# A change to a kernel

A Trainium2 kernel in raw Bass. Each change is traced through the code before it is run; then its result is given, and at the end why.

## The inputs

The reference program's inputs, by name, type and shape:

~~~text
L0_attn_x: float32 [8, 512, 128]
L0_attn_wavelengths: float32 [128]
L0_attn_phase_bias: float32 [128]
L0_attn_Wq: float32 [128, 128]
L0_attn_bq: float32 [128]
L0_attn_Wk: float32 [128, 128]
L0_attn_bk: float32 [128]
L0_attn_Wv: float32 [128, 128]
L0_attn_bv: float32 [128]
L0_attn_Wo: float32 [128, 128]
L0_attn_bo: float32 [128]
L0_ffn_gate_w: float32 [8, 128]
L0_ffn_expert_w: float32 [8, 128, 128]
L1_attn_W_in: float32 [128, 512]
L1_attn_K_conv: float32 [4, 1, 256]
L1_attn_b_conv: float32 [256]
L1_attn_W_x: float32 [128, 96]
L1_attn_W_dt: float32 [64, 256]
L1_attn_b_dt: float32 [256]
L1_attn_A_log: float32 [256, 16]
L1_attn_D: float32 [256]
L1_attn_W_out: float32 [256, 128]
L1_attn_b_out: float32 [128]
L1_ffn_sim_matrix: float32 [128, 16]
L1_ffn_gates: float32 [16]
L1_ffn_q_proj: float32 [16, 128, 64]
L1_ffn_k_proj: float32 [16, 128, 64]
L1_ffn_v_proj: float32 [16, 128, 64]
L1_ffn_o_proj: float32 [16, 64, 128]
~~~

## The kernel

This version passes the check below. Parts that the changes do not touch are left out, as marked.

~~~python
from contextlib import ExitStack
import math
import numpy as np
import concourse.bass as bass
from concourse import mybir
F32 = mybir.dt.float32
BF16 = mybir.dt.bfloat16
ALU = mybir.AluOpType
ACT = mybir.ActivationFunctionType
AX = mybir.AxisListType.X
P = 128
NB = 8
L = 512
NT = L // P
E1 = 8
E2 = 16
HD = 64
NS = 16
DI = 256
NH = DI // P
DR = 64
W3 = 96
EPS = 1e-5
TINY = 1e-24
LOW = -3.0e38
ROUND = 1.5 * 2.0 ** 23
TURN = float(np.nextafter(np.float32(2 * math.pi), np.float32(0)))
HEAD = 64
RING = 4
LINKS_FFN, LINKS_ATT, LINKS_MIX, LINKS_SCAN = 26, 12, 40, 22
def seen(count):
    return count + HEAD
PAIRS = E2 // 2
def experts_at(r, b):
    base = 2 * NB * E1 + r * NB * (E2 + PAIRS)
    return base if isinstance(b, int) and b == 0 else b * (E2 + PAIRS) + (base - PAIRS)
def pairs_at(r, b):
    after = experts_at(r, b + 1) + E2
    return after - E2 if isinstance(b, int) and b == NB - 1 else after
def step(steps, slot, at):
    if slot in at:
        next(steps, None)
def finish(steps):
    for _ in steps:
        pass
def overlapped(eng, front, main, chain=None, links=0):
    finish(front(0, 0))
    with eng.Fori(0, NB // 2 - 1) as i:
        if chain:
            chain.enter(i, 2 * links)
        for par in range(2):
            main(2 * i + par, par, front(2 * i + (par + 1), 1 - par))
        if chain:
            chain.leave(NB // 2 - 1, 2 * links)
    main(NB - 2, 0, front(NB - 1, 1))
    main(NB - 1, 1, iter(()))
def overlapped3(eng, front, experts, back, chain=None, links=0):
    finish(front(0, 0))
    experts(0, 0, iter(()), front(1, 1))
    with eng.Fori(0, NB // 2 - 1) as i:
        if chain:
            chain.enter(i, 2 * links)
        for k in range(2):
            par = (k + 1) % 2
            experts(2 * i + (k + 1), par, back(2 * i + k, 1 - par), front(2 * i + (k + 2), 1 - par))
        if chain:
            chain.leave(NB // 2 - 1, 2 * links)
    experts(NB - 1, 1, back(NB - 2, 0), iter(()))
    finish(back(NB - 1, 1))
class Chain:
    def __init__(self, eng, sem):
        self.eng, self.sem, self.before, self.inside, self.done = eng, sem, 0, 0, 0
    def link(self, instruction):
        instruction.then_inc(self.sem, 1)
        self.done += 1
        self.eng.wait_ge(self.sem, self.before + self.inside + self.done)
    def enter(self, i, links):
        self.before, self.done = self.before + self.done, 0
        self.inside = i * links
    def leave(self, times, links):
        assert self.done == links, (self.done, links)
        self.before, self.inside, self.done = self.before + times * links, 0, 0
def macaron(nc, x, wl, phase, WqT, bq, WkT, bk, Wv, bv, WoT, bo, gateT, expT, W_in, K_conv, b_conv, W_x,
            W_dt, b_dt, A_log, D, W_out, b_out, sim, gates, wqkv, wo2, out):
    with ExitStack() as ctx:
        def sb(name, shape, dt=F32):
            return ctx.enter_context(nc.sbuf_tensor(name, shape, dt))
        progress = []
        def sem(name):
            s = ctx.enter_context(nc.semaphore(name))
            progress.append(s)
            return s
        def plain(name):
            return ctx.enter_context(nc.semaphore(name))
# ... lines 95 to 116 left out
        sig = sb("sig", [P, E2])
        wqkv_sb = sb("wqkv_sb", [P, E2, 3 * HD])
        wo2_sb = sb("wo2_sb", [P, E2 // 2, P])
        win_sb = sb("win_sb", [P, 2 * DI])
        wx_sb = sb("wx_sb", [P, DR + 2 * NS])
        wdt_sb = sb("wdt_sb", [DR, DI])
        wout_sb = sb("wout_sb", [P, NH, P])
        kc = sb("kc", [P, NH, 4])
        bcv = sb("bcv", [P, NH])
        bdt = sb("bdt", [P, NH])
        dhalf = sb("dhalf", [P, NH])
        A = sb("A", [P, NH, NS])
        bout_row = sb("bout_row", [P, P])
        stats = sb("stats", [P, NT * 6])
        mv = sb("mv", [P, NT, 2])
        ve = sb("ve", [P, NT])
        rstd = sb("rstd", [P, NT])
        nsq = sb("nsq", [P, NT])
        invn = sb("invn", [P, NT])
        xn = sb("xn", [P, NT, P])
        xnT = [sb(f"xnT{i}", [P, L]) for i in range(2)]
        lg, eq, pos, oh1, oh2, wts, rem = (sb(n, [P, NT, E2]) for n in ("lg", "eq", "pos", "oh1", "oh2", "wts", "rem"))
        m1, m2, p1, den, anyon = (sb(n, [P, NT]) for n in ("m1", "m2", "p1", "den", "anyon"))
        ex = sb("ex", [P, NT, E2])
        w3 = sb("w3", [P, NT, W3], BF16)
        wT3 = [sb(f"wT3{i}", [W3, L], BF16) for i in range(2)]
        xe = [sb(f"xe{i}", [P, L]) for i in range(RING)]
        both = sb("both", [P, 16, L])
        trn = [both[:, i, :] for i in range(2)]
        whole = [both[:, 2 + i, :] for i in range(2)]
        frac = both[:, 4:8, :]
        feat = both[:, 8:12, :]
        PT = both[:, 12:16, :]
        vext = sb("vext", [P, NT, P + 2])
        rden = sb("rden", [P, NT])
        qk_sb = sb("qk_sb", [P, NT, P])
        v2 = sb("v2", [P, NT, 2, HD])
        qT = sb("qT", [HD, L])
        kT = sb("kT", [HD, L])
        smax = sb("smax", [P, NT])
        nmax = sb("nmax", [P, NT])
        dens = sb("dens", [P, NT])
        prob = [sb(f"prob{i}", [P, L]) for i in range(2)]
        prT = [sb(f"prT{i}", [P, L]) for i in range(2)]
        at2 = sb("at2", [P, L])
        upad = sb("upad", [P, NH, L + 4])
        cv = sb("cv", [P, NH, L])
        th = sb("th", [P, NH, L])
        u2 = [sb(f"u2{i}", [P, NH, L]) for i in range(2)]
        thr = sb("thr", [P, NH, L])
        g2 = [sb(f"g2{i}", [P, NH, L]) for i in range(2)]
        dlt = sb("dlt", [DR, L])
        az = sb("az", [P, NH, L])
        ez = sb("ez", [P, NH, L])
        lz = sb("lz", [P, NH, L])
        dt_ = [sb(f"dt{i}", [P, NH, L]) for i in range(2)]
        du = [sb(f"du{i}", [P, NH, L]) for i in range(2)]
        bc_f = sb("bc_f", [P, NT, 32])
        bc_r = sb("bc_r", [P, NT, 32])
        bc3 = sb("bc3", [P, NT, W3], BF16)
        bcT3 = [sb(f"bcT3{i}", [W3, L], BF16) for i in range(2)]
        Bs = [sb(f"Bs{i}", [P, L]) for i in range(2)]
        dA = [both[:, i, :] for i in range(RING)]
        dB = [both[:, RING + i, :] for i in range(RING)]
        hs = [sb(f"hs{i}", [P, L]) for i in range(RING)]
        hc = [both[:, 2 * RING + i, :] for i in range(RING)]
        yt = both[:, 12:14, :]
        yg = both[:, 14:16, :]
        xb = xe[0]
        bank = [ctx.enter_context(nc.psum_tensor(f"bank{i}", [P, L], F32)) for i in range(8)]
        x_in = plain("x_in")
        w_in = plain("w_in")
        set_pool, set_dve, set_pe, set_act = (plain(n) for n in ("set_pool", "set_dve", "set_pe", "set_act"))
        chain_dve = plain("chain_dve")
        chain_pool = plain("chain_pool")
        layer_done = plain("layer_done")
        stored = plain("stored")
        ln_var = sem("ln_var")
        ln_rstd = sem("ln_rstd")
        xn_made = sem("xn_made")
        xT_ps = sem("xT_ps")
        xT_sb = sem("xT_sb")
        nsq_made = sem("nsq_made")
        invn_made = sem("invn_made")
        lg_ps = sem("lg_ps")
        w3_made = sem("w3_made")
        wT_ps = sem("wT_ps")
        wT_sb = sem("wT_sb")
        bc_ps = sem("bc_ps")
        xe_made = sem("xe_made")
        xe_used = sem("xe_used")
        acc_ps = sem("acc_ps")
        acc_used = sem("acc_used")
        ex_in = sem("ex_in")
        ex_out = sem("ex_out")
        qk_ps, turn_used, frac_made, feat_made, v_ps, v_made, s_ps, p_made = (
            sem(n) for n in ("qk_ps", "turn_used", "frac_made", "feat_made", "v_ps", "v_made", "s_ps", "p_made"))
        qkv_sb, qkT_ps, qkT_sb, sc_ps, nmax_made, prob_made, pT_ps, pT_sb, at_ps, at_sb = (
            sem(n) for n in ("qkv_sb", "qkT_ps", "qkT_sb", "sc_ps", "nmax_made", "prob_made", "pT_ps", "pT_sb", "at_ps", "at_sb"))
        pj_ps, pj_used, u_sb, conv_made, th_made, thr_made, gates_made, ln_made, delta_made, bc_rows_ps, bc3_made, \
            bcT_ps, bcT_sb, B_ps, B_sb, C_ps, dA_made, dB_made, h_made, hc_made, hc_used, yg_made, cv_free, dlt_sb, ez_used = (
                sem(n) for n in ("pj_ps", "pj_used", "u_sb", "conv_made", "th_made", "thr_made", "gates_made",
                                 "ln_made", "delta_made", "bc_rows_ps", "bc3_made", "bcT_ps", "bcT_sb", "B_ps", "B_sb",
                                 "C_ps", "dA_made", "dB_made", "h_made", "hc_made", "hc_used", "yg_made", "cv_free",
                                 "dlt_sb", "ez_used"))
        loads = [
            (wq_sb[:], WqT), (wk_sb[:], WkT), (wv_sb[:], Wv), (wo_sb[:], WoT),
            (cols[:, 0:1], wl.unsqueeze(1)), (cols[:, 1:2], phase.unsqueeze(1)), (cols[:, 2:3], bq.unsqueeze(1)),
            (cols[:, 3:4], bk.unsqueeze(1)), (cols[:, 4:5], bv.unsqueeze(1)),
            (bo_row[:], bo.unsqueeze(0).to_broadcast([P, P])),
            (bout_row[:], b_out.unsqueeze(0).to_broadcast([P, P])),
            (sig[:], gates.unsqueeze(0).to_broadcast([P, E2])),
            (gate_sb[:], gateT), (exp_sb[:], expT), (sim_sb[:], sim), (wqkv_sb[:], wqkv), (wo2_sb[:], wo2),
            (win_sb[:], W_in), (wx_sb[:], W_x), (wdt_sb[:], W_dt),
            (wout_sb[:], W_out.rearrange("(h p) c -> p h c", p=P)),
            (kc[:], K_conv),
            (bcv[:], b_conv.rearrange("(h p) -> p h", p=P)), (bdt[:], b_dt.rearrange("(h p) -> p h", p=P)),
            (dhalf[:], D.rearrange("(h p) -> p h", p=P)), (A[:], A_log.rearrange("(h p) n -> p h n", p=P)),
        ]
        LOADED = 16 * len(loads)
        xr = x.rearrange("b (j p) c -> b p j c", p=P)
        outr = out.rearrange("b (j p) c -> b p j c", p=P)
        def tile(b, j):
            return xs[:, bass.ds(b * L + j * P, P)]
        def seq(b):
            return xs[:, bass.ds(b * L, L)]
        def layer_end(eng, k):
            eng.drain().then_inc(layer_done, 1)
            eng.wait_ge(layer_done, 4 * (k + 1))
        block = ctx.enter_context(nc.Block())
        @block.sync
        def _(sp):
            for s in progress:
                sp.sem_inc(s, HEAD)
            with nc.allow_non_contiguous_dma(reason="small vectors, one element to a partition"):
                for b in range(NB):
                    sp.dma_start(xs[:, b * L:(b + 1) * L].rearrange("p (j c) -> p j c", j=NT), xr[b]).then_inc(x_in, 16)
                    if b == 0:
                        for dst, src in loads:
                            sp.dma_start(dst, src).then_inc(w_in, 16)
            for b in range(NB):
                sp.wait_ge(acc_used, seen(5 * NB + b + 1))
                sp.dma_start(outr[b], xs[:, b * L:(b + 1) * L].rearrange("p (j c) -> p j c", j=NT)).then_inc(stored, 16)
            sp.wait_ge(stored, 16 * NB)
        @block.gpsimd
        def _(pool):
            chain = Chain(pool, chain_pool)
            chain.link(pool.memset(ident[:], 0.0))
            pool.affine_select(out=ident[:], in_=ident[:], compare_op=ALU.not_equal, fill=1.0, base=0,
                               pattern=[[-1, P]], channel_multiplier=1).then_inc(set_pool, 1)
            pool.memset(ones[:], 1.0).then_inc(set_pool, 1)
            pool.memset(half_neg[:], -0.5).then_inc(set_pool, 1)
            chain.link(pool.memset(causal[:], 0.0))
            pool.affine_select(out=causal[:], in_=causal[:], compare_op=ALU.is_ge, fill=LOW, base=0,
                               pattern=[[-1, P]], channel_multiplier=1).then_inc(set_pool, 1)
            chain.link(pool.memset(pick32[:], 0.0))
            for part in range(3):
                chain.link(pool.affine_select(out=pick32[:], in_=pick32[:], compare_op=ALU.not_equal, fill=1.0,
                                              base=-32 * part, pattern=[[-1, 32]], channel_multiplier=1))
            pool.iota(rev[:], pattern=[[0, NT], [-1, E2]], base=E2, channel_multiplier=0,
                      allow_small_or_imprecise_dtypes=True).then_inc(set_pool, 1)
            for m in (upad[:, :, 0:1], upad[:, :, L + 1:L + 4], w3[:], bc3[:]):
                chain.link(pool.memset(m, 0.0))
            pool.memset(vext[:, :, P:P + 2], 1.0).then_inc(set_pool, 1)
            pool.wait_ge(set_dve, 3)
            pool.wait_ge(set_pool, 6)
            pool.tensor_tensor(simn[:], simq[:], half_neg[:], ALU.pow).then_inc(set_pool, 1)
            layer_end(pool, 0)
            def rstd_of(g):
                pool.wait_ge(ln_var, seen(g + 1))
                pool.tensor_tensor(rstd[:], ve[:], half_neg[:, 0:NT], ALU.pow).then_inc(ln_rstd, 1)
            def invn_of(n):
                pool.wait_ge(nsq_made, seen(n + 1))
                pool.tensor_tensor(invn[:], nsq[:], half_neg[:, 0:NT], ALU.pow).then_inc(invn_made, 1)
            def norms(layer):
                with pool.Fori(0, NB) as b:
                    rstd_of(layer * NB + b)
                    if layer in (3, 5):
                        invn_of((layer // 4) * NB + b)
            def scan(layer):
                def front(b, par):
                    rstd_of(layer * NB + b)
                    yield
                def main(b, par, ahead):
                    pool.wait_ge(gates_made, seen(NH * (b + 1)))
                    for s in range(NS):
                        pool.wait_ge(B_sb, seen(b * NS + s + 1))
                        for h in range(NH):
                            k = NH * s + h
                            pool.wait_ge(h_made, seen(b * NS * NH + k + 1 - RING))
                            pool.tensor_tensor(dB[k % RING], du[par][:, h, :], Bs[s % 2][:], ALU.mult).then_inc(dB_made, 1)
                        step(ahead, s, (0,))
                overlapped(pool, front, main)
            for layer in range(6):
                if layer == 4:
                    scan(layer)
                else:
                    norms(layer)
                layer_end(pool, layer + 1)
        @block.scalar
        def _(act):
            act.wait_ge(w_in, LOADED)
            act.activation(sig[:], sig[:], ACT.Exp, scale=-1.0).then_inc(set_act, 1)
            act.activation(A[:], A[:], ACT.Exp).then_inc(set_act, 1)
            act.wait_ge(set_pe, 1)
            act.activation(wvo[:], bank[0][:, 0:P], ACT.Copy).then_inc(set_act, 1)
            layer_end(act, 0)
            def xT_copy(g, par, reader=None, count=None):
                act.wait_ge(xT_ps, seen(g + 1))
                if reader is not None:
                    act.wait_ge(reader, seen(count))
                act.activation(xnT[par][:], bank[0][:], ACT.Copy).then_inc(xT_sb, 1)
            def wT_copy(n, par, spreads):
                act.wait_ge(wT_ps, seen(n + 1))
                act.wait_ge(bc_ps, seen(spreads))
                act.activation(wT3[par][:], bank[1][0:W3, 0:L // 2].bitcast(BF16), ACT.Copy).then_inc(wT_sb, 1)
            def ffn(layer, r):
                with act.Fori(0, NB // 2) as i:
                    for par in range(2):
                        b = 2 * i + par
                        n = r * NB + b
                        xT_copy(layer * NB + b, par, xe_made, (n - 1) * E1)
                        act.wait_ge(ex_in, seen(n + 1))
                        act.activation(ex[:, :, 0], m2[:], ACT.Exp).then_inc(ex_out, 1)
                        wT_copy(n, par, (n - 1) * E1)
            def attention(layer):
                def front(b, par):
                    xT_copy(layer * NB + b, par, v_ps, b - 1)
                    yield
                    act.wait_ge(s_ps, seen(NT * b))
                    for k in range(4):
                        act.wait_ge(frac_made, seen(4 * b + k + 1))
                        act.activation(feat[:, k, :], frac[:, k, :], ACT.Sin, scale=TURN).then_inc(feat_made, 1)
                    yield
                def main(b, par, ahead):
                    act.wait_ge(acc_ps, seen(b))
                    for k in range(NT):
                        act.wait_ge(s_ps, seen(NT * b + k + 1))
                        act.activation(PT[:, k, :], bank[2 + k % 2][:], ACT.Exp, scale=1.0 / math.sqrt(P)).then_inc(p_made, 1)
                        step(ahead, k, (0,))
                    finish(ahead)
                overlapped(act, front, main)
            def routed(layer, r):
                def front(b, par):
                    n = r * NB + b
                    if isinstance(b, int) and b < 2:
                        xT_copy(layer * NB + b, par)
                    else:
                        xT_copy(layer * NB + b, par, xe_made, experts_at(r, b - 1) + 1)
                    act.wait_ge(ex_in, seen(2 * NB + n + 1))
                    act.activation(ex[:], lg[:], ACT.Exp).then_inc(ex_out, 1)
                    yield
                    wT_copy(2 * NB + n, par, experts_at(r, 0) if isinstance(b, int) and b < 2 else pairs_at(r, b - 2) + PAIRS)
                    yield
                def back(b, par):
                    n = r * NB + b
                    act.wait_ge(qkT_ps, seen(n + 1))
                    act.activation(qT[:], bank[0][0:HD, :], ACT.Copy).then_inc(qkT_sb, 1)
                    act.activation(kT[:], bank[0][HD:P, :], ACT.Copy).then_inc(qkT_sb, 1)
                    for t in range(NT):
                        w = (t + 1) * P
                        act.wait_ge(nmax_made, seen(NT * n + t + 1))
                        act.wait_ge(pT_ps, seen(NT * n + t - 1))
                        act.activation(prob[t % 2][:, 0:w], bank[6][:, 0:w], ACT.Exp, bias=nmax[:, t:t + 1],
                                       scale=HD ** -0.5, accum_out=dens[:, t:t + 1]).then_inc(prob_made, 1)
                        act.wait_ge(pT_ps, seen(NT * n + t + 1))
                        act.wait_ge(at_ps, seen(NT * n + t - 1))
                        act.activation(prT[t % 2][:, 0:w], bank[0][:, 0:w], ACT.Copy).then_inc(pT_sb, 1)
                    act.wait_ge(at_ps, seen(NT * (n + 1)))
                    act.activation(at2[:], bank[7][:], ACT.Copy).then_inc(at_sb, 1)
                    yield
                def experts(b, par, behind, ahead):
                    finish(behind)
                    next(ahead, None)
                    act.wait_ge(xe_used, seen(experts_at(r, b) + E2))
                    for h in range(2):
                        qkv = bank[4 + h][:, 0:2 * 3 * HD].rearrange("p (j c) -> p j c", j=2)
                        act.activation(qk_sb[:, 2 * h:2 * h + 2, :], qkv[:, :, 0:P], ACT.Copy).then_inc(qkv_sb, 1)
                        for d in range(2):
                            act.activation(v2[:, 2 * h:2 * h + 2, d, :], qkv[:, :, P:3 * HD], ACT.Copy).then_inc(qkv_sb, 1)
                    finish(ahead)
                overlapped3(act, front, experts, back)
            def scan(layer):
                def front(b, par):
                    xT_copy(layer * NB + b, par, pj_ps, 7 * (b - 2) + 5)
                    yield
                    U = 7 * b
                    for h in range(NH):
                        act.wait_ge(pj_ps, seen(U + h + 1))
                        act.wait_ge(conv_made, seen(NH * b - 1 + h))
                        act.activation(upad[:, h, 1:L + 1], bank[7][:], ACT.Copy).then_inc(pj_used, 1)
                        yield
                    act.wait_ge(gates_made, seen(NH * b))
                    for h in range(NH):
                        act.wait_ge(pj_ps, seen(U + 2 + h + 1))
                        act.activation(thr[:, h, :], bank[7][:], ACT.Tanh, scale=0.5).then_inc(thr_made, 1)
                        yield
                    for h in range(NH):
                        act.wait_ge(conv_made, seen(NH * b + h + 1))
                        act.activation(th[:, h, :], cv[:, h, :], ACT.Tanh, scale=0.5).then_inc(th_made, 1)
                        if h == 0:
                            yield
                            act.wait_ge(pj_ps, seen(U + 5))
                            act.activation(dlt[:], bank[7][0:DR, :], ACT.Copy).then_inc(pj_used, 1)
                        yield
                    act.wait_ge(bcT_ps, seen(b + 1))
                    act.activation(bcT3[par][:], bank[1][0:W3, 0:L // 2].bitcast(BF16), ACT.Copy).then_inc(bcT_sb, 1)
                    yield
                    for h in range(NH):
                        act.wait_ge(pj_ps, seen(U + 5 + h + 1))
                        act.activation(az[:, h, :], bank[7][:], ACT.Abs, bias=bdt[:, h:h + 1]).then_inc(ez_used, 1)
                        act.wait_ge(ez_used, seen(4 * b + 2 * h + 1))
                        act.activation(ez[:, h, :], az[:, h, :], ACT.Exp, scale=-1.0).then_inc(ez_used, 1)
                        yield
                    act.wait_ge(ez_used, seen(4 * b + 4))
                    for h in range(NH):
                        act.activation(lz[:, h, :], ez[:, h, :], ACT.Ln, bias=1.0).then_inc(ln_made, 1)
                    yield
                def main(b, par, ahead):
                    act.wait_ge(gates_made, seen(NH * (b + 1)))
                    for s in range(NS):
                        act.wait_ge(B_ps, seen(b * NS + s + 1))
                        act.wait_ge(dB_made, seen(NH * (b * NS + s - 1)))
                        act.activation(Bs[s % 2][:], bank[2][:], ACT.Copy).then_inc(B_sb, 1)
                        for h in range(NH):
                            k = NH * s + h
                            act.wait_ge(h_made, seen(b * NS * NH + k + 1 - RING))
                            act.activation(dA[k % RING], dt_[par][:, h, :], ACT.Exp, scale=A[:, h, s:s + 1]).then_inc(dA_made, 1)
                        step(ahead, s, (2, 3, 4, 5, 7, 8, 9, 10, 11, 12, 13, 14))
                    finish(ahead)
                overlapped(act, front, main)
            for layer, work in enumerate((lambda: ffn(0, 0), lambda: attention(1), lambda: ffn(2, 1),
                                          lambda: routed(3, 0), lambda: scan(4), lambda: routed(5, 1))):
                work()
                layer_end(act, layer + 1)
        @block.tensor
        def _(pe):
            pe.wait_ge(w_in, LOADED)
            pe.matmul(bank[0][:, 0:P], wv_sb[:], wo_sb[:], start=True, stop=True).then_inc(set_pe, 1)
            pe.wait_ge(set_dve, 2)
            pe.matmul(bank[1][:, 0:P], bv_wide[:], wo_sb[:], start=True, stop=True).then_inc(set_pe, 1)
            pe.wait_ge(set_pool, 2)
            pe.matmul(bank[2][:, 0:E2], ones[:], simq[:], start=True, stop=True).then_inc(set_pe, 1)
            layer_end(pe, 0)
            def xT(g):
                pe.wait_ge(xT_sb, seen(g))
                for j in range(NT):
                    pe.wait_ge(xn_made, seen(NT * g + j + 1))
                    m = pe.transpose(bank[0][:, j * P:(j + 1) * P], xn[:, j, :], ident[:])
                m.then_inc(xT_ps, 1)
            def logits(g, n, par, w, e):
                pe.wait_ge(xT_sb, seen(g + 1))
                pe.wait_ge(wT_sb, seen(n))
                for j in range(NT):
                    m = pe.matmul(bank[1][:, j * e:(j + 1) * e], xnT[par][:, j * P:(j + 1) * P], w[:, 0:e], start=True, stop=True)
                m.then_inc(lg_ps, 1)
            def transpose3(parts, ready, count, done):
                pe.wait_ge(ready, count)
                rows = bank[1][0:W3, 0:L // 2].bitcast(BF16)
                for j in range(NT):
                    m = pe.transpose(rows[:, j * P:(j + 1) * P], parts[:, j, :], identb[:])
                m.then_inc(done, 1)
            def experts(first, count, spread3, weight, banks, width, selector, beside):
                def bc(e):
                    pe.wait_ge(xe_made, seen(first + e - 1))
                    pe.matmul(bank[2 + e % 2][:], selector(e), spread3[:], start=True, stop=True).then_inc(bc_ps, 1)
                per = NT // len(banks)
                bc(0)
                for e in range(count):
                    if e + 1 < count:
                        bc(e + 1)
                    pe.wait_ge(xe_made, seen(first + e + 1))
                    for j in range(NT):
                        m = pe.matmul(banks[j // per][:, (j % per) * width:(j % per + 1) * width],
                                      xe[e % RING][:, j * P:(j + 1) * P], weight[:, e, :],
                                      start=(e == 0 and j % per == 0), stop=(e == count - 1 and j % per == per - 1))
                    m.then_inc(xe_used, 1)
                    beside(e)
            def routing(g, n, par, w, e):
                xT(g)
                yield
                logits(g, n, par, w, e)
                yield
                transpose3(w3, w3_made, seen(n + 1), wT_ps)
                yield
            def ffn(layer, r):
                def front(b, par):
                    return routing(layer * NB + b, r * NB + b, par, gate_sb, E1)
                def main(b, par, ahead):
                    n = r * NB + b
                    pe.wait_ge(wT_sb, seen(n + 1))
                    pe.wait_ge(acc_used, seen(layer * NB + b - 1))
                    experts(n * E1, E1, wT3[par], exp_sb, [bank[7 - par]], P, lambda e: pick[:, e, :],
                            lambda e: step(ahead, e, (2, 4)))
                    finish(ahead)
                overlapped(pe, front, main)
# ... lines 513 to 527 left out
                def main(b, par, ahead):
                    for k in range(NT):
                        pe.wait_ge(feat_made, seen(4 * b + 4))
                        pe.wait_ge(p_made, seen(NT * b + k - 1))
                        for c in range(2):
                            m = pe.matmul(bank[2 + k % 2][:], feat[:, 2 + c, k * P:(k + 1) * P], feat[:, c, :],
                                          start=(c == 0), stop=(c == 1))
                        m.then_inc(s_ps, 1)
                        step(ahead, k, (0, 1))
                    pe.wait_ge(acc_used, seen(layer * NB + b))
                    pe.wait_ge(v_made, seen(b + 1))
                    for k in range(NT):
                        pe.wait_ge(p_made, seen(NT * b + k + 1))
                        for j in range(NT):
                            m = pe.matmul(bank[(7, 1)[j // 2]][:, (j % 2) * (P + 2):(j % 2 + 1) * (P + 2)],
                                          PT[:, k, j * P:(j + 1) * P], vext[:, k, :],
                                          start=(k == 0 and j % 2 == 0), stop=(k == NT - 1 and j % 2 == 1))
                    m.then_inc(acc_ps, 1)
                    finish(ahead)
                overlapped(pe, front, main)
            def routed(layer, r):
                def front(b, par):
                    n = r * NB + b
                    if not (isinstance(b, int) and b < 2):
                        pe.wait_ge(pT_sb, seen(NT * (n - 1)))
                    yield from routing(layer * NB + b, 2 * NB + n, par, simn, E2)
                def back(b, par):
# ... lines 555 to 562 left out
                    def scores(t):
                        pe.wait_ge(prob_made, seen(NT * n + t))
                        s = bank[6]
                        q = qT[:, t * P:(t + 1) * P]
                        pe.matmul(s[:, t * P:(t + 1) * P], q, kT[:, t * P:(t + 1) * P], start=True, stop=False)
                        m = pe.matmul(s[:, t * P:(t + 1) * P], identb[:], causal[:], start=False, stop=True)
                        if t:
                            m = pe.matmul(s[:, 0:t * P], q, kT[:, 0:t * P], start=True, stop=True)
                        m.then_inc(sc_ps, 1)
# ... lines 572 to 574 left out
                    for t in range(NT):
                        pe.wait_ge(prob_made, seen(NT * n + t + 1))
                        pe.wait_ge(pT_sb, seen(NT * n + t))
                        for k in range(t + 1):
                            m = pe.transpose(bank[0][:, k * P:(k + 1) * P], prob[t % 2][:, k * P:(k + 1) * P], ident[:])
                        m.then_inc(pT_ps, 1)
                        if t + 1 < NT:
                            scores(t + 1)
                        yield
                        if t == 0:
                            pe.wait_ge(acc_used, seen(g))
                        pe.wait_ge(pT_sb, seen(NT * n + t + 1))
                        for k in range(t + 1):
                            m = pe.matmul(bank[7][:, t * P:(t + 1) * P], v2[:, k, :, :].rearrange("p a c -> p (a c)"),
                                          prT[t % 2][:, k * P:(k + 1) * P], start=(k == 0), stop=(k == t))
                        m.then_inc(at_ps, 1)
                        yield
                def pairs(b, par, beside):
                    pe.wait_ge(at_sb, seen(r * NB + b + 1))
                    experts(pairs_at(r, b), PAIRS, wT3[par], wo2_sb, [bank[7]], P,
                            lambda e: pick2[:, e, :, :].rearrange("p a c -> p (a c)"), beside)
                def middle(b, par, behind, ahead):
                    pe.wait_ge(wT_sb, seen(2 * NB + r * NB + b + 1))
                    pe.wait_ge(qkv_sb, seen(6 * (r * NB + b)))
                    def beside(e):
                        step(behind, e, range(0, 13))
                        step(ahead, e, (13, 15))
                    experts(experts_at(r, b), E2, wT3[par], wqkv_sb, [bank[4], bank[5]], 3 * HD, lambda e: pick[:, e, :], beside)
                    if not (isinstance(b, int) and b == 0):
                        pairs(b - 1, 1 - par, lambda e: step(ahead, e, (6,)))
                    finish(ahead)
                def last(b, par):
                    yield from back(b, par)
                    if isinstance(b, int) and b == NB - 1:
                        pairs(b, par, lambda e: None)
                overlapped3(pe, front, middle, last)
            def scan(layer):
                def front(b, par):
                    g = layer * NB + b
                    U = 7 * b
                    xT(g)
                    yield
                    pe.wait_ge(xT_sb, seen(g + 1))
                    pe.wait_ge(bcT_sb, seen(b))
                    for j in range(NT):
                        m = pe.matmul(bank[1][:, j * 32:(j + 1) * 32], xnT[par][:, j * P:(j + 1) * P], wx_sb[:, DR:DR + 32], start=True, stop=True)
                    m.then_inc(bc_rows_ps, 1)
                    pe.wait_ge(acc_used, seen(g - 1))
                    for k in range(2 * NH):
                        if k:
                            pe.wait_ge(pj_used, seen(U + k))
                        pe.matmul(bank[7][:], win_sb[:, k * P:(k + 1) * P], xnT[par][:], start=True, stop=True).then_inc(pj_ps, 1)
                        yield
                    pe.wait_ge(pj_used, seen(U + 4))
                    pe.matmul(bank[7][0:DR, :], wx_sb[:, 0:DR], xnT[par][:], start=True, stop=True).then_inc(pj_ps, 1)
                    yield
                    transpose3(bc3, bc3_made, seen(b + 1), bcT_ps)
                    yield
                    for h in range(NH):
                        pe.wait_ge(pj_used, seen(U + 5 + h))
                        pe.matmul(bank[7][:], wdt_sb[:, h * P:(h + 1) * P], dlt[:], start=True, stop=True).then_inc(pj_ps, 1)
                        yield
                def main(b, par, ahead):
                    pe.wait_ge(bcT_sb, seen(b + 1))
                    def spread(s):
                        pe.wait_ge(B_sb, seen(b * NS + s))
                        pe.matmul(bank[2][:], pick[:, s, :], bcT3[par][:], start=True, stop=True).then_inc(B_ps, 1)
                        pe.wait_ge(hc_made, seen(NH * (b * NS + s - 1)))
                        pe.matmul(bank[(3, 6)[s % 2]][:], pick[:, NS + s, :], bcT3[par][:], start=True, stop=True).then_inc(C_ps, 1)
                    spread(0)
                    for s in range(NS):
                        if s + 1 < NS:
                            spread(s + 1)
                        for h in range(NH):
                            k = NH * s + h
                            pe.wait_ge(hc_made, seen(b * NS * NH + k + 1))
                            if s == 0:
                                pe.wait_ge(yg_made, seen(NH * b))
                            pe.matmul(bank[4 + h][:], ident[:], hc[k % RING], start=(s == 0), stop=(s == NS - 1)).then_inc(hc_used, 1)
                        step(ahead, s, (1, 2, 3, 4, 6, 8, 9, 10, 12))
                    finish(ahead)
                    pe.wait_ge(pj_used, seen(7 * (b + 1) if isinstance(b, int) and b == NB - 1 else 7 * (b + 2)))
                    pe.wait_ge(yg_made, seen(NH * (b + 1)))
                    for j in range(NT):
                        for h in range(NH):
                            m = pe.matmul(bank[7][:, j * P:(j + 1) * P], yg[:, h, j * P:(j + 1) * P], wout_sb[:, h, :],
                                          start=(h == 0), stop=(h == NH - 1))
                    m.then_inc(acc_ps, 1)
                overlapped(pe, front, main)
            for layer, work in enumerate((lambda: ffn(0, 0), lambda: attention(1), lambda: ffn(2, 1),
                                          lambda: routed(3, 0), lambda: scan(4), lambda: routed(5, 1))):
                work()
                layer_end(pe, layer + 1)
        @block.vector
        def _(dve):
            chain = Chain(dve, chain_dve)
            link = chain.link
            def over(v, e):
                return v.unsqueeze(2).to_broadcast([P, NT, e])
            dve.wait_ge(w_in, LOADED)
            dve.tensor_tensor(simq[:], sim_sb[:], sim_sb[:], ALU.mult).then_inc(set_dve, 1)
            dve.tensor_copy(bv_wide[:], cols[:, 4:5].to_broadcast([P, P])).then_inc(set_dve, 1)
            link(dve.tensor_scalar(turn[:, 0:1], cols[:, 0:1], 1e-8, None, ALU.add))
            link(dve.reciprocal(turn[:, 0:1], turn[:, 0:1]))
            link(dve.tensor_scalar(turn[:, 0:1], turn[:, 0:1], 1.0 / (2 * math.pi), None, ALU.mult))
            link(dve.tensor_scalar(turn[:, 3:4], cols[:, 1:2], 1.0 / (2 * math.pi), None, ALU.mult))
            for k in range(2):
                link(dve.scalar_tensor_tensor(turn[:, 1 + k:2 + k], cols[:, 2 + k:3 + k], turn[:, 0:1], turn[:, 3:4], ALU.mult, ALU.add))
            link(dve.tensor_scalar(dhalf[:], dhalf[:], 0.5, None, ALU.mult))
            dve.wait_ge(set_act, 2)
            link(dve.tensor_scalar(sig[:], sig[:], 1.0, None, ALU.add))
            link(dve.reciprocal(sig[:], sig[:]))
            link(dve.tensor_scalar(A[:], A[:], -1.0, None, ALU.mult))
            dve.wait_ge(set_pe, 3)
            link(dve.tensor_tensor(brow[:], bank[1][:, 0:P], bo_row[:], ALU.add))
            dve.tensor_scalar(simq[:], bank[2][:, 0:E2], TINY, None, ALU.max).then_inc(set_dve, 1)
            dve.wait_ge(set_pool, 6)
            link(dve.tensor_copy(identb[:], ident[:]))
            link(dve.tensor_copy(pick[:], pick32[:].unsqueeze(2).to_broadcast([W3, 32, P])))
            link(dve.tensor_copy(pick2[:].rearrange("k e a c -> k (e a) c"), pick32[:, 0:E2].unsqueeze(2).to_broadcast([W3, E2, HD])))
            dve.wait_ge(set_pool, 7)
            link(dve.tensor_tensor(simn[:], simn[:], sim_sb[:], ALU.mult))
            layer_end(dve, 0)
            dve.wait_ge(x_in, 16 * NB)
            def norm(g, b):
                for j in range(NT):
                    last = dve.bn_stats(stats[:, 6 * j:6 * j + 6], tile(b, j))
                link(last)
                st = stats[:].rearrange("p (j k) -> p j k", k=6)
                dve.tensor_tensor(mv[:, :, 0], st[:, :, 1], st[:, :, 4], ALU.add)
                dve.tensor_tensor(mv[:, :, 1], st[:, :, 2], st[:, :, 5], ALU.add)
                link(dve.tensor_tensor(ve[:], st[:, :, 1], st[:, :, 4], ALU.subtract))
                dve.tensor_scalar(mv[:, :, 0], mv[:, :, 0], 0.5, None, ALU.mult)
                link(dve.scalar_tensor_tensor(ve[:], ve[:], 0.25, ve[:], ALU.mult, ALU.mult))
# ... lines 709 to 716 left out
            def argmax(v, top, onehot, e):
                link(dve.tensor_reduce(top, v, AX, ALU.max))
                link(dve.tensor_tensor(eq[:, :, 0:e], v, over(top, e), ALU.is_equal))
                link(dve.tensor_tensor(pos[:, :, 0:e], eq[:, :, 0:e], rev[:, :, 0:e], ALU.mult))
                link(dve.tensor_reduce(p1[:], pos[:, :, 0:e], AX, ALU.max))
                link(dve.tensor_tensor(onehot, rev[:, :, 0:e], over(p1[:], e), ALU.is_equal))
            def top_two(e):
                argmax(lg[:, :, 0:e], m1[:], oh1[:, :, 0:e], e)
                link(dve.scalar_tensor_tensor(rem[:, :, 0:e], oh1[:, :, 0:e], LOW, lg[:, :, 0:e], ALU.mult, ALU.add))
                argmax(rem[:, :, 0:e], m2[:], oh2[:, :, 0:e], e)
            def three_parts(v, r, parts, e, done):
                link(dve.tensor_copy(parts[:, :, 0:e], v))
                link(dve.tensor_tensor(r, v, parts[:, :, 0:e], ALU.subtract))
                link(dve.tensor_copy(parts[:, :, 32:32 + e], r))
                link(dve.tensor_tensor(r, r, parts[:, :, 32:32 + e], ALU.subtract))
                dve.tensor_copy(parts[:, :, 64:64 + e], r).then_inc(done, 1)
            def scale_tiles(first, count, what, beside):
                for e in range(count):
                    dve.wait_ge(bc_ps, seen(first + e + 1))
                    dve.wait_ge(xe_used, seen(first + e + 1 - RING))
                    dve.tensor_tensor(xe[e % RING][:], what, bank[2 + e % 2][:], ALU.mult).then_inc(xe_made, 1)
                    beside(e)
            def ffn(layer, r):
# ... lines 740 to 757 left out
                def main(b, par, ahead):
                    n = r * NB + b
                    dve.wait_ge(xT_sb, seen(layer * NB + b + 1))
                    scale_tiles(n * E1, E1, xnT[par][:], lambda e: step(ahead, e, (0, 1, 5, 6)))
                    finish(ahead)
                    dve.wait_ge(xe_used, seen((n + 1) * E1))
                    dve.scalar_tensor_tensor(seq(b), bank[7 - par][:], 0.5, seq(b), ALU.mult, ALU.add).then_inc(acc_used, 1)
# ... lines 765 to 784 left out
                def main(b, par, ahead):
                    for _ in range(3):
                        next(ahead, None)
                    dve.wait_ge(acc_ps, seen(b + 1))
                    for h in range(2):
                        pv = bank[(7, 1)[h]][:, 0:2 * (P + 2)].rearrange("p (j c) -> p j c", j=2)
                        link(dve.reciprocal(rden[:, 2 * h:2 * h + 2], pv[:, :, P]))
                    for j in range(NT):
                        o = (j % 2) * (P + 2)
                        m = dve.scalar_tensor_tensor(tile(b, j), bank[(7, 1)[j // 2]][:, o:o + P], rden[:, j:j + 1], tile(b, j), ALU.mult, ALU.add)
                    m.then_inc(acc_used, 1)
                    finish(ahead)
# ... lines 797 to 826 left out
                def back(b, par):
                    n = r * NB + b
                    for t in range(NT):
                        dve.wait_ge(sc_ps, seen(NT * n + t + 1))
                        link(dve.tensor_reduce(smax[:, t:t + 1], bank[6][:, 0:(t + 1) * P], AX, ALU.max))
                        dve.tensor_scalar(nmax[:, t:t + 1], smax[:, t:t + 1], -HD ** -0.5, None, ALU.mult).then_inc(nmax_made, 1)
                        yield
                    if isinstance(b, int) and b == NB - 1:
                        pairs(b, lambda e: None)
                def pairs(b, beside):
                    n = r * NB + b
                    first = pairs_at(r, b)
                    dve.wait_ge(at_sb, seen(n + 1))
                    scale_tiles(first, PAIRS, at2[:], beside)
                    link(dve.tensor_scalar(rden[:], dens[:], 2.0, None, ALU.mult))
                    link(dve.reciprocal(rden[:], rden[:]))
                    dve.wait_ge(xe_used, seen(first + PAIRS))
                    for j in range(NT):
                        m = dve.scalar_tensor_tensor(tile(b, j), bank[7][:, j * P:(j + 1) * P], rden[:, j:j + 1], tile(b, j), ALU.mult, ALU.add)
                    m.then_inc(acc_used, 1)
                def middle(b, par, behind, ahead):
                    def beside(e):
                        step(behind, e, (2, 4, 6, 8))
                        step(ahead, e, (10, 11))
                    dve.wait_ge(xT_sb, seen(layer * NB + b + 1))
                    scale_tiles(experts_at(r, b), E2, xnT[par][:], beside)
                    next(ahead, None)
                    if not (isinstance(b, int) and b == 0):
                        pairs(b - 1, lambda e: step(ahead, e, (2,)))
                    finish(ahead)
                overlapped3(dve, front, middle, back, chain, LINKS_MIX)
            def scan(layer):
                def front(b, par):
                    U = 7 * b
# ... lines 861 to 887 left out
                    for h in range(NH):
                        dve.wait_ge(pj_used, seen(U + 6 + h))
                        dve.wait_ge(ln_made, seen(NH * b + h + 1))
                        link(dve.tensor_tensor(dt_[par][:, h, :], dt_[par][:, h, :], lz[:, h, :], ALU.add))
                        dve.scalar_tensor_tensor(du[par][:, h, :], dt_[par][:, h, :], 0.5, u2[par][:, h, :], ALU.mult, ALU.mult).then_inc(gates_made, 1)
                        yield
                def main(b, par, ahead):
                    K = b * NS * NH
                    def times_C(k):
                        dve.wait_ge(h_made, seen(K + k + 1))
                        dve.wait_ge(C_ps, seen(b * NS + k // NH + 1))
                        dve.wait_ge(hc_used, seen(K + k + 1 - RING))
                        dve.tensor_tensor(hc[k % RING], hs[k % RING][:], bank[(3, 6)[(k // NH) % 2]][:], ALU.mult).then_inc(hc_made, 1)
                    for k in range(NS * NH):
                        dve.wait_ge(dA_made, seen(K + k + 1))
                        dve.wait_ge(dB_made, seen(K + k + 1))
                        dve.wait_ge(hc_made, seen(K + k + 1 - RING))
                        dve.tensor_tensor_scan(hs[k % RING][:], dA[k % RING], dB[k % RING], 0.0, ALU.mult, ALU.add).then_inc(h_made, 1)
                        if k:
                            times_C(k - 1)
                        step(ahead, k, (0, 2, 7, 8, 10, 12, 15, 18, 22, 26, 29, 30, 31))
                    times_C(NS * NH - 1)
                    dve.wait_ge(hc_used, seen(K + NS * NH))
                    for h in range(NH):
                        link(dve.scalar_tensor_tensor(yt[:, h, :], u2[par][:, h, :], dhalf[:, h:h + 1], bank[4 + h][:], ALU.mult, ALU.add))
                    for h in range(NH):
                        dve.scalar_tensor_tensor(yg[:, h, :], yt[:, h, :], 0.5, g2[par][:, h, :], ALU.mult, ALU.mult).then_inc(yg_made, 1)
                    finish(ahead)
                    dve.wait_ge(acc_ps, seen(NB + b + 1))
                    link(dve.tensor_tensor(xb[:].rearrange("p (j c) -> p j c", j=NT), bank[7][:].rearrange("p (j c) -> p j c", j=NT),
                                           bout_row[:].unsqueeze(1).to_broadcast([P, NT, P]), ALU.add))
                    dve.tensor_tensor(seq(b), seq(b), xb[:], ALU.add).then_inc(acc_used, 1)
# ... lines 920 to 924 left out
def kernel(**inputs):
# ... lines 926 to 944 left out
    for name, v in laid.items():
        v = _np.ascontiguousarray(v)
        arrays[f"in_{name}_dram"] = v
        args.append(nc.dram_tensor(f"in_{name}_dram", v.shape, _mybir.dt.from_np(v.dtype), kind="ExternalInput").ap())
    args.append(nc.dram_tensor("out_0_dram", (8, 512, 128), _mybir.dt.float32, kind="ExternalOutput").ap())
# ... lines 950 to 953 left out
~~~

## The check

Each version is built for the chip and then run in the instruction-level simulator with its race detector on. The run must end, and the outputs must be finite and agree with the reference within bounds. A version can fail by a data race, a semaphore race, a deadlock, NaN or inf, wrong values, a read of memory that it has not written, or a refusal by the build. The simulator fills memory that was never written with NaN and refuses most reads of bytes that still belong to an earlier tile.

## Change 1, to the kernel above

~~~diff
--- before.py
+++ after.py
@@ -26,6 +26,7 @@
 ROUND = 1.5 * 2.0 ** 23
 TURN = float(np.nextafter(np.float32(2 * math.pi), np.float32(0)))
 HEAD = 64
+LEAD = 2
 RING = 4
 LINKS_FFN, LINKS_ATT, LINKS_MIX, LINKS_SCAN = 26, 12, 40, 22
 def seen(count):
@@ -175,7 +176,7 @@
         bc_r = sb("bc_r", [P, NT, 32])
         bc3 = sb("bc3", [P, NT, W3], BF16)
         bcT3 = [sb(f"bcT3{i}", [W3, L], BF16) for i in range(2)]
-        Bs = [sb(f"Bs{i}", [P, L]) for i in range(2)]
+        Bs = prob + prT
         dA = [both[:, i, :] for i in range(RING)]
         dB = [both[:, RING + i, :] for i in range(RING)]
         hs = [sb(f"hs{i}", [P, L]) for i in range(RING)]
@@ -304,7 +305,7 @@
                         for h in range(NH):
                             k = NH * s + h
                             pool.wait_ge(h_made, seen(b * NS * NH + k + 1 - RING))
-                            pool.tensor_tensor(dB[k % RING], du[par][:, h, :], Bs[s % 2][:], ALU.mult).then_inc(dB_made, 1)
+                            pool.tensor_tensor(dB[k % RING], du[par][:, h, :], Bs[s % RING][:], ALU.mult).then_inc(dB_made, 1)
                         step(ahead, s, (0,))
                 overlapped(pool, front, main)
             for layer in range(6):
@@ -433,11 +434,16 @@
                         act.activation(lz[:, h, :], ez[:, h, :], ACT.Ln, bias=1.0).then_inc(ln_made, 1)
                     yield
                 def main(b, par, ahead):
+                    def copy_B(s):
+                        act.wait_ge(B_ps, seen(b * NS + s + 1))
+                        act.wait_ge(dB_made, seen(NH * (b * NS + s + 1 - RING)))
+                        act.activation(Bs[s % RING][:], bank[2][:], ACT.Copy).then_inc(B_sb, 1)
+                    for s in range(LEAD):
+                        copy_B(s)
                     act.wait_ge(gates_made, seen(NH * (b + 1)))
                     for s in range(NS):
-                        act.wait_ge(B_ps, seen(b * NS + s + 1))
-                        act.wait_ge(dB_made, seen(NH * (b * NS + s - 1)))
-                        act.activation(Bs[s % 2][:], bank[2][:], ACT.Copy).then_inc(B_sb, 1)
+                        if s + LEAD < NS:
+                            copy_B(s + LEAD)
                         for h in range(NH):
                             k = NH * s + h
                             act.wait_ge(h_made, seen(b * NS * NH + k + 1 - RING))
@@ -636,15 +642,20 @@
                         yield
                 def main(b, par, ahead):
                     pe.wait_ge(bcT_sb, seen(b + 1))
-                    def spread(s):
+                    def spread_B(s):
                         pe.wait_ge(B_sb, seen(b * NS + s))
                         pe.matmul(bank[2][:], pick[:, s, :], bcT3[par][:], start=True, stop=True).then_inc(B_ps, 1)
+                    def spread_C(s):
                         pe.wait_ge(hc_made, seen(NH * (b * NS + s - 1)))
                         pe.matmul(bank[(3, 6)[s % 2]][:], pick[:, NS + s, :], bcT3[par][:], start=True, stop=True).then_inc(C_ps, 1)
-                    spread(0)
+                    for s in range(LEAD):
+                        spread_B(s)
+                    spread_C(0)
                     for s in range(NS):
+                        if s + LEAD < NS:
+                            spread_B(s + LEAD)
                         if s + 1 < NS:
-                            spread(s + 1)
+                            spread_C(s + 1)
                         for h in range(NH):
                             k = NH * s + h
                             pe.wait_ge(hc_made, seen(b * NS * NH + k + 1))
~~~

### Trace

1. The diff, hunk by hunk.
   - Hunk 1 adds `LEAD = 2`.
   - Hunk 2 turns `Bs` from two own tensors into `prob + prT`, four slots, all [P, L] F32.
   - Hunk 3 makes Pool read `Bs[s % RING]`.
   - Hunk 4, ACT scan `main`: adds `copy_B`, which waits on `B_ps` and `dB_made`, reads bank 2, writes `Bs[s % RING]` and increments `B_sb`. Two copies come before the `gates_made` wait, then `copy_B(s + LEAD)` heads each trip.
   - Hunk 5, PE scan `main`: splits `spread` into `spread_B` (bank 2, `B_ps`) and `spread_C` (banks 3 and 6, `C_ps`). B runs two ahead, C one ahead.

2. Names and space. `prob` and `prT` are Python lists of two tensors each, both made above the new line, so the sum is a four-entry list and every `[:]` is legal. Two 2 KiB-per-partition tensors disappear, so space shrinks. ACT reads PSUM and writes SBUF, and Pool reads SBUF only, so the operands are legal.

3. Does the alias collide with `routed` in layers 3 and 5? There ACT writes `prob` and `prT`, and PE reads them. Each of the four engines ACT, PE, Pool and DVE ends a layer with `eng.drain().then_inc(layer_done, 1)` and `eng.wait_ge(layer_done, 4 * (k + 1))`. The Trainium skill's PSUM page says a drain waits for the engine to go fully idle, so an increment on it is a completion signal. Layer 3's PE reads end before layer 4's first copy, and Pool's layer 4 reads end before layer 5. Closed by the barrier.

4. Is a `Bs` slot overwritten too early? `copy_B(s)` waits `dB_made >= seen(NH * (b*NS + s + 1 - RING))`.
   - b=0, s=0: 64 - 6 = 58, already met by the head of 64. Slot 0 is fresh.
   - b=0, s=4: 64 + 2 = 66, both dB of s=0 finished. Slot 0 is free.
   - b=0, s=15: 64 + 24 = 88, both dB of s=11 finished. Slot 3 is free.
   - b=1, s=0: 64 + 26 = 90, both dB of s=12 in b=0 finished. Slot 0 is free, since NS is a multiple of RING.
   
   Pool reads slot `s % 4` after `B_sb >= seen(b*NS + s + 1)`, the copy of that same s. Closed both ways.

5. Is bank 2 overwritten before it is copied? `spread_B(s)` waits `B_sb >= seen(b*NS + s)`, which is the copy of s-1, and `copy_B(s)` waits `B_ps >= seen(b*NS + s + 1)`. PE and ACT alternate on the bank. Banks 3 and 6: `spread_C(s)` waits for both hc of s-2, the last readers of that bank. Closed.

6. Does the prologue get through? For b=0, relative to 64:
   - PE: `spread_B(0)` makes B_ps 1. `spread_B(1)` waits for B_sb 1.
   - ACT: `copy_B(0)` makes B_sb 1. PE goes on to B_ps 2, and `copy_B(1)` makes B_sb 2.
   - PE: `spread_C(0)` waits on hc_made -2, which is met, so C_ps is 1.
   - ACT waits `gates_made >= 2`. `front(0, 0)` was finished before `main`, and its printed DVE lines supply both increments. Parts of that front are left out, but it is not altered here.
   
   The prologue completes.

7. Trip s=0:
   - PE: `spread_B(2)` waits for B_sb 2, met, giving B_ps 3. `spread_C(1)` waits hc_made 0, giving C_ps 2. Then h=0 waits hc_made 1 and h=1 waits hc_made 2.
   - ACT: `copy_B(2)` waits B_ps 3 and dB_made -2, both met, giving B_sb 3. Then dA 0 and dA 1 give dA_made 2. `step(ahead, 0, ...)` does nothing, since 0 is not in the tuple.
   - Pool: dB 0 and dB 1, then further dB as B_sb allows.
   - DVE: k=0 scans h 0. k=1 scans h 1, then `times_C(0)` makes hc_made 1.
   - PE takes k=0, then stands at h=1 waiting for hc_made 2.

8. Who supplies hc_made 2? It is `times_C(1)`, called on DVE in trip k=2 through `if k: times_C(k - 1)`. That call comes after the scan of k=2, which first executes `dve.wait_ge(dA_made, seen(K + k + 1))`, so dA_made must reach 3. The third dA is k=2, which is s=1, h=0, on ACT.

9. Can ACT issue that dA? Trip s=1 on ACT begins with `copy_B(3)`, since 1 + 2 < 16. Its first line is `act.wait_ge(B_ps, seen(b * NS + s + 1))`, asking for B_ps 4. PE has issued B for s = 0, 1 and 2 only, so B_ps is 3. The fourth comes from `spread_B(3)` at the head of PE's trip s=1. PE reaches that only after its h=1 wait in trip s=0, on hc_made 2.

10. Does anything break the cycle? ACT at `copy_B(3)` needs PE's `spread_B(3)`, behind PE's wait for hc_made 2, behind DVE's `times_C(1)`, behind the scan needing dA_made 3, behind ACT's `copy_B(3)`.
    - DVE's `step(ahead, 0, ...)` runs a piece of the next front after k=0. It may itself wait, but it makes no dA and no `B_ps`.
    - Apart from SP's head of 64, `B_ps` is incremented in one place only and `dA_made` in one place only.
    - `seen` adds to the waits the same 64 that SP's `sem_inc` adds to the semaphores.
    
    Nothing releases any of the three.

11. The old order, as a test of the counts: `spread(1)` stood at the head of PE's trip s=0 and ACT's trip s=1 needed B_ps 2, already posted before PE blocked on hc_made 2. ACT then issued dA 2, DVE scanned k=2 and posted hc_made 2. The old code needed B one PE trip earlier than ACT's use. The new code places B for s+2 at the head of both trips s, so that slack is gone, because DVE's `times_C` lags one scan.

12. The `Bs` alias and ring close, and so does bank 2. The wait cycle of steps 7 to 10 is certain on every schedule, in the first `main` of layer 4, with no earlier race or bad value found in the changed lines. The forecast is that ACT, PE and DVE stand still at b=0, with Pool soon waiting behind them, and the run does not end.

Verdict before the run: it deadlocks (chance of passing: 3 in 100).

### Result

The version deadlocked.

~~~text
DeadlockException: Deadlock detected!
simulate(): machine quiescent with 5 timeline(s) still parked — deadlock:
  Core 0: ACT waits for PE, PE waits for DVE, DVE waits for ACT.
  The program has branches, so an instruction said to be still to come may never run.
  Core 0: ACT is stuck at I-1422 (RegisterAlu, just before kernel.py:440): B_ps (Sem159) is 67 and must be >= 68. PE I-5033 (Matmult, kernel.py:647) adds 1 on each pass of its loop, and PE is stuck in that loop at I-5068; 63 more instructions would add to it.
  Core 0: PE is stuck at I-5068 (EventSemaphore, just before kernel.py:664): hc_made (Sem165) is 65 and must be >= 66. DVE I-10442 (TensorTensor, kernel.py:911) adds 1 on each pass of its loop, and DVE is stuck in that loop at I-10446; 127 more instructions would add to it.
  Core 0: DVE is stuck at I-10446 (EventSemaphore, just before kernel.py:916): dA_made (Sem162) is 66 and must be >= 67. ACT I-1413 (Activation, kernel.py:450) adds 1 on each pass of its loop, and ACT is stuck in that loop at I-1422; 127 more instructions would add to it.
  Core 0: PL is stuck at I-324 (RegisterAlu, just before kernel.py:308): B_sb (Sem160) is 67 and must be >= 68. ACT I-1378 (Activation, kernel.py:440) adds 1 on each pass of its loop, and ACT is stuck in that loop at I-1422; 63 more instructions would add to it.
  Core 0: SP is stuck at I-148 (DMACopy, kernel.py:260): acc_used (Sem125) is 96 and must be >= 105. DVE I-10918 (TensorTensor, kernel.py:930) would add 1, but comes 235 instructions after I-10446, where DVE is stuck; 7 more instructions would add to it.
~~~

## Trying a fix

Steps 7 to 10 found this: B_ps stands at 67 of 68 on ACT, hc_made at 65 of 66 on PE, dA_made at 66 of 67 on DVE. ACT's `copy_B(s + LEAD)` must follow its trip's dA and `step`, which keeps both leads.

~~~diff
--- before.py
+++ after.py
@@ -443,6 +443,4 @@
                     act.wait_ge(gates_made, seen(NH * (b + 1)))
                     for s in range(NS):
-                        if s + LEAD < NS:
-                            copy_B(s + LEAD)
                         for h in range(NH):
                             k = NH * s + h
@@ -450,4 +448,6 @@
                             act.activation(dA[k % RING], dt_[par][:, h, :], ACT.Exp, scale=A[:, h, s:s + 1]).then_inc(dA_made, 1)
                         step(ahead, s, (2, 3, 4, 5, 7, 8, 9, 10, 11, 12, 13, 14))
+                        if s + LEAD < NS:
+                            copy_B(s + LEAD)
                     finish(ahead)
                 overlapped(act, front, main)
~~~

ACT now issues dA 2 before `copy_B(3)`, so DVE reaches `times_C(1)` and PE reaches `spread_B(3)`. A copy after `step` in trip s needs only PE's head of trip s, as the original copy of s+1 did. The ring waits on `dB_made` are unchanged. The remaining risk is the two copies before the `gates_made` wait in later batches, or a left-out front that relied on older order; both look small. Chance of passing: 92 in 100.

The patched version passed the check.

The run confirms that the cycle is gone and that the alias, the ring and both prologues pass the check; the patched version was not run on a chip. The patch cures the fault and keeps `s + LEAD` on both queues. It gives up issuing the copy ahead of its trip's dA and front piece, so at the dA of trip s ACT has copied B only through s + 1, where change 1 meant s + 2. The try's "must follow its trip's dA and `step`" is too strong: the cycle asks only for one dA of the trip first. PE's `spread_B(s + LEAD)` could be moved a trip earlier instead, with `LEAD` B matmuls and one more before the loop (not run).

## Why change 1 failed

The rule is a count. Within a batch, for s from 1 on, ACT's copy at the head of trip s has 2s dA posted, while PE reaches its own trip s only after 2s hc, which take 2s+1 dA. The old kernel was protected by `spread(s + 1)`: B for ACT's trip s was issued in PE's trip s-1.

A chip would be harmed: the waits themselves are circular, and the Trainium skill's page on debugging hangs lists an unsatisfiable set of waits as a cause. Neither version has a chip run (not run).

The trace in hindsight. The forecast before the first run was right, and by the true cause. Steps 7 to 10 decided it, and they hold: their counts of 3, 1 and 2 are those of the message once the head of 64 is added. Step 6 left part of DVE's `front` unseen. The result settles that doubt, since ACT passed its `gates_made` wait and posted two dA. It also settles step 10's doubt over `step(ahead, 0, ...)`, since DVE is parked at the `dA_made` wait and not inside the next front. The patched version's pass bears the cause out.

To carry over. When a copy or a producing matmul is moved several steps ahead on two in-order queues, count at its new place how many increments each queue has already posted, and follow the peer's wait through every engine between, including one whose consumer lags a step, as `times_C(k - 1)` does here.
